# A change to a kernel

A Trainium2 kernel in Tile. Each change is traced through the code before it is run; then its result is given, and at the end why.

## The inputs

The reference program's inputs, by name, type and shape:

~~~text
L0_attn_hidden_states: float32 [2, 1024, 256]
L0_attn_Wqkv_w: float32 [4096, 256]
L0_attn_Wqkv_b: float32 [4096]
L0_attn_lambda_q1: float32 [128]
L0_attn_lambda_k1: float32 [128]
L0_attn_lambda_q2: float32 [128]
L0_attn_lambda_k2: float32 [128]
L0_attn_subln_w: float32 [256]
L0_attn_out_w: float32 [256, 2048]
L0_attn_out_b: float32 [256]
L0_ffn_W1: float32 [1024, 256]
L0_ffn_W2: float32 [256, 1024]
L0_ffn_W3: float32 [1024, 256]
L1_attn_Wq: float32 [256, 256]
L1_attn_bq: float32 [256]
L1_attn_Wk: float32 [256, 256]
L1_attn_bk: float32 [256]
L1_attn_Wv: float32 [256, 256]
L1_attn_bv: float32 [256]
L1_attn_Wo: float32 [256, 256]
L1_attn_bo: float32 [256]
L1_ffn_w12: float32 [8, 256, 256]
L1_ffn_w3: float32 [8, 256, 128]
L1_ffn_router_w: float32 [8, 256]
L1_ffn_expert_bias: float32 [8]
L1_ffn_sw1: float32 [1024, 256]
L1_ffn_sw2: float32 [1024, 256]
L1_ffn_sw3: float32 [256, 1024]
~~~

## The kernel

This version passes the check below. Parts that the changes do not touch are left out, as marked.

~~~python
# ... lines 1 to 12 stand in the diff
PSUM = bass.MemoryType.PSUM
P = 128
B, S, D = 2, 1024, 256
NT = B * S
NCH = NT // P
NB = NT // 512
CB = S // P
EPS = 1e-5
NEG = -1.0e30
G = 4
HD = 128
LAMBDA_INIT = 0.8 - 0.6 * math.exp(-0.3 * 1)
QSCALE = HD ** -0.5
FF = 1024
# ... lines 27 to 46 stand in the diff
        nc.sync.dma_start(out=xc, in_=t["x"][c * P : (c + 1) * P, :])
# ... lines 48 to 64 stand in the diff
    def load(pool, shape, src, name, tag=None, bufs=None):
        w = pool.tile(shape, F32, tag=tag or name, name=name, bufs=bufs)
        nc.sync.dma_start(out=w, in_=src)
        return w
    def rsqrt(dst, src, scale, n):
        nc.gpsimd.tensor_scalar(dst, src, scale, EPS, ALU.mult, ALU.add)
        nc.gpsimd.tensor_tensor(dst, dst, neg_half[:, :n], ALU.pow)
    def layernorm(xc, dst=None):
        st = small.tile([P, 6], F32, tag="ln_st", name="ln_st")
        nc.vector.bn_stats(st, xc)
        mv = small.tile([P, 2], F32, tag="ln_mv", name="ln_mv")
        nc.vector.bn_aggr(mv, st)
        rs = small.tile([P, 1], F32, tag="ln_rs", name="ln_rs")
        rsqrt(rs, mv[:, 1:2], 1.0, 1)
        nc.vector.tensor_scalar(
            xc if dst is None else dst, xc, mv[:, 0:1], rs, ALU.subtract, ALU.mult
        )
    def transposed(blk):
        xt = xtp.tile([P, 2, 512], F32, tag="xt", name=f"xt{blk}")
        for kc in range(2):
            pt = ps_bank("pxt")
            for c in range(4):
                nc.tensor.transpose(
                    pt[:, c * P : (c + 1) * P],
                    xs[blk * 4 + c][:, kc * P : (kc + 1) * P],
                    ident,
                )
            if kc == 0:
                nc.scalar.copy(xt[:, kc, :], pt)
            else:
                nc.vector.tensor_copy(xt[:, kc, :], pt)
        return xt
    def project(dst, w, cols, xt):
        for kc in range(2):
            nc.tensor.matmul(
# ... lines 100 to 105 stand in the diff
    wk = l0.enter_context(tc.tile_pool(name="wk", bufs=2))
    def load_group(g):
        return load(wgp, [P, 2, 1024], t["wqkv"][g], f"wg{g}", tag="wg")
    wg_next = load_group(0)
    bqk = load(l0c, [P, 24], t["bqk"], "bqk")
    bv = load(l0c, [P, 1024], t["bv"].partition_broadcast(P), "bv")
    lam4 = load(l0c, [P, 4, HD], t["lam"].partition_broadcast(P), "lam4")
    outw = load(l0c, [P, 16, D], t["outw"].rearrange("(c p) n -> p c n", p=P), "outw")
    sub = load(l0c, [P, 2], t["subln"], "sub")
    outb = load(const, [P, D], t["outb"].partition_broadcast(P), "outb")
    w1 = load(wf, [P, 2, FF], t["w1"].rearrange("(k p) f -> p k f", p=P), "w1", tag="wa")
    w3 = load(wf, [P, 2, FF], t["w3"].rearrange("(k p) f -> p k f", p=P), "w3", tag="wb")
    had = load(l0c, [P, P], t["had"], "had")
    bqs = l0c.tile([P, 16], F32, tag="bqs", name="bqs")
    nc.vector.tensor_scalar(bqs, bqk[:, :16], QSCALE, None, ALU.mult)
    lprod = l0c.tile([P, 2, HD], F32, tag="lprod", name="lprod")
    nc.vector.tensor_tensor(lprod, lam4[:, 0:2, :], lam4[:, 2:4, :], ALU.mult)
    lsum = l0c.tile([P, 2], F32, tag="lsum", name="lsum")
    nc.vector.tensor_reduce(lsum, lprod, AX.X, ALU.add)
    lexp = l0c.tile([P, 2], F32, tag="lexp", name="lexp")
    nc.scalar.activation(lexp, lsum, AF.Exp)
    neglam = l0c.tile([P, 1], F32, tag="neglam", name="neglam")
    nc.vector.scalar_tensor_tensor(
        neglam, lexp[:, 1:2], LAMBDA_INIT, lexp[:, 0:1], ALU.subtract, ALU.subtract
    )
    outw_v = outw.rearrange("p (h e) n -> p h e n", e=2)
    for e in range(2):
        nc.gpsimd.tensor_scalar(
            outw_v[:, :, e, :], outw_v[:, :, e, :], sub[:, e : e + 1],
            1.0 - LAMBDA_INIT, ALU.mult, ALU.mult,
        )
    xts = [transposed(blk) for blk in range(NB)]
    for c in range(NCH):
        nc.gpsimd.tensor_tensor(xs[c], xs[c], outb, ALU.add)
    def hadamard_w2():
        raw = qkv.tile([P, NF, D], F32, tag="q", name="w2raw", bufs=3)
        nc.sync.dma_start(out=raw, in_=t["w2"].rearrange("(c p) n -> p c n", p=P))
        tmp = qkv.tile([P, NF, D], F32, tag="q", name="w2tmp", bufs=3)
        dst = wf.tile([P, NF, D], F32, tag="wc", name="w2h")
        for f2 in range(NF // 2):
            pw = ps_bank("pw2")
# ... lines 147 to 154 left out
        src, to = tmp, dst
        for h in (1, 2, 4):
# ... lines 157 to 160 left out
            src, to = to, src
        return dst
    def l0_project(g, b, wg):
        qs = []
        for hh in range(2):
            q = qkv.tile([P, 2, S], F32, tag="q", name=f"q{g}{b}{hh}", bufs=3)
            for m in range(2):
                i = 2 * hh + m
                for n in range(2):
                    pq = ps_bank("pq")
                    project(pq, wg, bass.ts(i, P), xts[2 * b + n])
                    nc.scalar.activation(
                        q[:, m, n * 512 : (n + 1) * 512], pq, AF.Identity,
                        bias=bqs[:, 4 * g + i : 4 * g + i + 1], scale=QSCALE,
                    )
            qs.append(q)
        k = qkv.tile([P, 2, S], F32, tag="k", name=f"k{g}{b}")
        for m in range(2):
            for n in range(2):
                pk = ps_bank("pk")
                project(pk, wg, bass.ds(512 + m * P, P), xts[2 * b + n])
                j = 16 + 2 * g + m
                nc.vector.tensor_scalar(
                    k[:, m, n * 512 : (n + 1) * 512], pk, bqk[:, j : j + 1], None, ALU.add
                )
        v = qkv.tile([P, CB, D], F32, tag="v", name=f"v{g}{b}")
        for c in range(CB):
            pv = ps_bank("pv")
            xt = xts[2 * b + c // 4]
            for kc in range(2):
                nc.tensor.matmul(
                    pv[:, :D], lhsT=xt[:, kc, bass.ts(c % 4, P)],
                    rhs=wg[:, kc, 768:1024], start=kc == 0, stop=kc == 1,
                )
            nc.vector.tensor_tensor(
                v[:, c, :], pv[:, :D], bv[:, g * D : (g + 1) * D], ALU.add
            )
        return qs, k, v
    def l0_scores(q, k, qi, hh, r1):
        w = (qi + 1) * P
        es = []
        ssum = small.tile([P, 2], F32, tag="ssum", name="ssum")
        for m in range(2):
            sc = ps_wide("sc")
            scf = sc.rearrange("p a n -> p (a n)")
            for k0 in range(0, w, 512):
                k1 = min(k0 + 512, w)
                nc.tensor.matmul(
                    scf[:, k0:k1], lhsT=q[:, m, bass.ts(qi, P)], rhs=k[:, m, k0:k1],
# ... lines 210 to 216 stand in the diff
            e = wk.tile([P, S], F32, tag=f"e{m}", name=f"e{m}")
            nc.scalar.activation(
                e[:, :w], scf[:, :w], AF.Exp, bias=nm, accum_out=ssum[:, m : m + 1]
            )
            es.append(e)
        rr = small.tile([P, 2], F32, tag="rr", name="rr")
        nc.vector.reciprocal(rr, ssum)
        cf = small.tile([P, 1], F32, tag="cf", name="cf")
        nc.vector.tensor_scalar(
            cf, ssum[:, 0:1], neglam, rr[:, 1:2], ALU.mult, ALU.mult
        )
        nc.vector.tensor_copy(r1[:, hh : hh + 1], rr[:, 0:1])
        nc.vector.scalar_tensor_tensor(
            es[0][:, :w], es[1][:, :w], cf, es[0][:, :w], ALU.mult, ALU.add
        )
        return es[0]
    def l0_values(p, v, qi, hh, po):
        pT = wk.tile([P, S], F32, tag="pT", name="pT")
        for k0 in range(0, qi + 1, 4):
            n = min(4, qi + 1 - k0)
            pt = ps_bank("ppt")
            for i in range(n):
                nc.tensor.transpose(pt[:, bass.ts(i, P)], p[:, bass.ts(k0 + i, P)], ident)
            if k0 == 0:
                nc.scalar.copy(pT[:, : n * P], pt[:, : n * P])
            else:
                nc.vector.tensor_copy(pT[:, k0 * P : (k0 + n) * P], pt[:, : n * P])
        for kc in range(qi + 1):
            nc.tensor.matmul(
                po[:, hh * D : (hh + 1) * D], lhsT=pT[:, bass.ts(kc, P)], rhs=v[:, kc, :],
                start=kc == 0, stop=kc == qi,
            )
    def l0_out(g, c, po, r1):
        ss = small.tile([P, 2], F32, tag="ss", name="ss")
        sq = wk.tile([P, D], F32, tag="sq", name="sq")
        for hh in range(2):
            nc.scalar.activation(
                sq, po[:, hh * D : (hh + 1) * D], AF.Square,
                scale=r1[:, hh : hh + 1], accum_out=ss[:, hh : hh + 1],
            )
        rs = small.tile([P, 2], F32, tag="rs", name="rs")
        rsqrt(rs, ss, 1.0 / D, 2)
        nc.gpsimd.tensor_tensor(rs, rs, r1, ALU.mult)
        on = wk.tile([P, 4, P], F32, tag="on", name="on")
# ... lines 261 to 265 left out
        pt = ps_bank("pot")
        for i in range(4):
            nc.tensor.transpose(pt[:, bass.ts(i, P)], on[:, i, :], ident)
        oT = wk.tile([P, 4, P], F32, tag="oT", name="oT")
        nc.scalar.copy(oT.rearrange("p c n -> p (c n)"), pt)
        py = ps_bank("py")
        for i in range(4):
            nc.tensor.matmul(
                py[:, :D], lhsT=oT[:, i, :], rhs=outw[:, 4 * g + i, :],
                start=i == 0, stop=i == 3,
            )
        nc.vector.tensor_tensor(xs[c], xs[c], py[:, :D], ALU.add)
        if g == G - 1:
            layernorm(xs[c])
    values, outs = deque(), deque()
    w2h = None
    for g in range(G):
# ... lines 283 to 285 left out
        for b in range(B):
            if g == 1 and b == 0:
                w2h = hadamard_w2()
            qs, k, v = l0_project(g, b, wg)
            for qi in range(CB):
                r1 = small.tile([P, 2], F32, tag="r1", name="r1")
                hold = {}
                for hh in range(2):
                    p = l0_scores(qs[hh], k, qi, hh, r1)
                    if values:
                        values.popleft()()
                    if outs and hh == 1:
                        outs.popleft()()
                    def step(p=p, v=v, qi=qi, hh=hh, hold=hold, g=g, b=b, r1=r1):
                        if hh == 0:
                            hold["po"] = ps_bank("po")
                        l0_values(p, v, qi, hh, hold["po"])
                        if hh == 1:
                            outs.append(lambda: l0_out(g, b * CB + qi, hold["po"], r1))
                    values.append(step)
    while values:
        values.popleft()()
    while outs:
        outs.popleft()()
    l0.close()
    wl = ctx.enter_context(tc.tile_pool(name="wl", bufs=1))
    wq = load(wl, [P, 2, 512], t["wq"].rearrange("(k p) f -> p k f", p=P), "wq")
    wkk = load(wl, [P, 2, 512], t["wk"].rearrange("(k p) f -> p k f", p=P), "wkk")
    wv = load(wl, [P, 2, D], t["wv"].rearrange("(k p) f -> p k f", p=P), "wv")
# ... lines 315 to 330 stand in the diff
            sg = wp.tile([P, 512], F32, tag="sg", name="sg")
# ... lines 332 to 529 stand in the diff
            allow_small_or_imprecise_dtypes=True,
        )
        def route(xt):
            def tl(name, n=E):
                return small.tile([P, 4, n], F32, tag="rt_" + name, name="rt_" + name, bufs=2)
            def wide(a):
                return a.to_broadcast([P, 4, E])
            pr = ps_bank("pr")
            prv = pr[:, : 4 * E].rearrange("p (c e) -> p c e", e=E)
            for c in range(4):
                for kc in range(2):
                    nc.tensor.matmul(
                        prv[:, c, :], lhsT=xt[:, kc, bass.ts(c, P)], rhs=wr[:, kc, :],
                        start=kc == 0, stop=kc == 1,
                    )
            sc = tl("sc")
            nc.scalar.activation(sc, prv, AF.Sigmoid)
            sel = tl("sel")
            nc.vector.tensor_tensor(
                sel, sc, be.unsqueeze(1).to_broadcast([P, 4, E]), ALU.add
            )
            picked = []
            for i in range(2):
                mx = tl(f"mx{i}", 1)
                nc.vector.tensor_reduce(mx, sel, AX.X, ALU.max)
                cand = tl(f"cand{i}")
                nc.vector.tensor_tensor(cand, sel, wide(mx), ALU.is_equal)
                nc.vector.tensor_tensor(cand, cand, rank, ALU.mult)
                first = tl(f"first{i}", 1)
                nc.vector.tensor_reduce(first, cand, AX.X, ALU.max)
                oh = tl(f"oh{i}")
                nc.vector.tensor_tensor(oh, cand, wide(first), ALU.is_equal)
                picked.append(oh)
                if i == 0:
                    nc.vector.scalar_tensor_tensor(
                        sel, oh, -3.0e38, sel, ALU.mult, ALU.add
                    )
            comb = tl("comb")
            nc.vector.tensor_tensor(comb, picked[0], picked[1], ALU.add)
            nc.vector.tensor_tensor(comb, comb, sc, ALU.mult)
            tot = tl("tot", 1)
            nc.vector.tensor_reduce(tot, comb, AX.X, ALU.add)
            nc.vector.tensor_scalar(tot, tot, 1e-9, None, ALU.add)
            nc.vector.reciprocal(tot, tot)
            nc.vector.tensor_tensor(comb, comb, wide(tot), ALU.mult)
            return comb
        def f1_down(blk, hS, hR, comb):
            for c in range(4):
                xc = xs[4 * blk + c]
                po = ps_bank("pd1")
                for f in range(NF):
                    nc.tensor.matmul(
                        po[:, :D], lhsT=hS[:, f, bass.ts(c, P)], rhs=sw3[:, f, :],
                        start=f == 0, stop=f == NF - 1,
                    )
                nc.vector.tensor_tensor(xc, xc, po[:, :D], ALU.add)
                for e2 in range(E // 2):
                    pe = ps_bank("pe1")
                    for i in range(2):
                        nc.tensor.matmul(
                            pe[:, i * D : (i + 1) * D],
                            lhsT=hR[:, 2 * e2 + i, bass.ts(c, P)], rhs=we3[:, 2 * e2 + i, :],
                            start=True, stop=True,
                        )
                    for i in range(2):
                        e = 2 * e2 + i
                        nc.vector.scalar_tensor_tensor(
                            xc, pe[:, i * D : (i + 1) * D], comb[:, c, e : e + 1], xc,
                            ALU.mult, ALU.add,
                        )
                y = wp.tile([P, D], F32, tag="y", name="y")
                layernorm(xc, y)
                c0 = (4 * blk + c) * P
                nc.sync.dma_start(out=out[c0 : c0 + P, :], in_=y)
        prev = None
# ... lines 605 to 617 stand in the diff
        f1_down(*prev)
def _arrays(i):
    import numpy as np
    a = {k: np.asarray(v) for k, v in i.items()}
    f = np.float32
    w = a["L0_attn_Wqkv_w"]
    groups = []
    for g in range(G):
        rows = np.concatenate(
            [
                w[g * 512 : (g + 1) * 512],
                w[2048 + g * 256 : 2048 + (g + 1) * 256],
                w[3072 + g * 256 : 3072 + (g + 1) * 256],
            ]
        )
        groups.append(rows.T.reshape(2, P, 1024).transpose(1, 0, 2))
    bias = a["L0_attn_Wqkv_b"]
    had = np.ones((1, 1), f)
# ... lines 636 to 655 stand in the diff
        "bqk": bias[:3072].reshape(24, P).T,
        "bv": bias[3072:],
        "lam": np.stack(
            [a["L0_attn_lambda_" + n] for n in ("q1", "q2", "k1", "k2")]
        ),
        "outw": a["L0_attn_out_w"].T,
        "outb": a["L0_attn_out_b"],
        "subln": a["L0_attn_subln_w"].reshape(2, P).T,
        "w1": a["L0_ffn_W1"].T,
# ... lines 665 to 677 stand in the diff
        "we3": a["L1_ffn_w3"].transpose(0, 2, 1).reshape(E * P, D),
        "wr": a["L1_ffn_router_w"].T,
        "be": a["L1_ffn_expert_bias"],
        "sw1": a["L1_ffn_sw1"].T,
        "sw2": a["L1_ffn_sw2"].T,
        "sw3": a["L1_ffn_sw3"].T,
    }
    return {k: np.ascontiguousarray(v) for k, v in d.items()}
def kernel(**inputs):
    import concourse.bacc as _bacc
    import concourse.tile as _tile
    from concourse.bass_utils import run_bass_kernel_spmd as _run
    nc = _bacc.Bacc("TRN2", target_bir_lowering=False, num_devices=1)
    arrays, args = {}, {}
    for name, a in _arrays(inputs).items():
        arrays[f"in_{name}_dram"] = a
        args[name] = nc.dram_tensor(
            f"in_{name}_dram", a.shape, mybir.dt.from_np(a.dtype), kind="ExternalInput"
        ).ap()
    out = nc.dram_tensor("out_dram", (NT, D), F32, kind="ExternalOutput").ap()
    with _tile.TileContext(nc) as tc:
        block_kernel(tc, args, out)
    r = _run(nc, [arrays], core_ids=[0])
    return r.results[0]["out_dram"].reshape(B, S, D)
~~~

## The check

Each version is built for the chip and then run in the instruction-level simulator with its race detector on. The run must end, and the outputs must be finite and agree with the reference within bounds. A version can fail by a data race, a semaphore race, a deadlock, NaN or inf, wrong values, a read of memory that it has not written, or a refusal by the build. The simulator fills memory that was never written with NaN and refuses most reads of bytes that still belong to an earlier tile. Tile gives a tile its slot at its first write; tiles of one tag take their slots in the order in which the code first writes them, while other ready work may be reordered; a deadlock over slots is found when the kernel is built. The race detector takes semaphore waits and drains, with what follows from them, as order. Queue order serves between TensorE's matmuls and transposes, except in the row-tile case below; on another engine it does not order a compute instruction's write after an earlier compute instruction's read, whatever the distance. It also counts as data races, when nothing orders them, two engines on one PSUM bank and 32-partition quadrant, reads included; two matmuls from different row tiles of one tiling mode into one bank and quadrant; and two Pool instructions in which different Q7 cores both read or both write the same 16 partitions, the cores being counted from each operand's start partition. A wait on an engine's compute instruction covers its earlier compute instructions. Most reads of SBUF or PSUM bytes last written under another tensor's name are refused, padding included.

## Change 1, to the kernel above

~~~diff
--- before.py
+++ after.py
@@ -1,12 +1,14 @@
 import math
 from collections import deque
 from contextlib import ExitStack
+from functools import partial
 import concourse.bass as bass
 import concourse.tile as tile
 from concourse import mybir
 from concourse.masks import make_identity
 from concourse._compat import with_exitstack
 F32 = mybir.dt.float32
+F32R = mybir.dt.float32r
 AF = mybir.ActivationFunctionType
 ALU = mybir.AluOpType
 AX = mybir.AxisListType
@@ -27,20 +29,36 @@
 NF = FF // P
 NH, DH = 16, 16
 NTL = 4
+RD = 4 * DH
+RS = RD + 2
+RM = RS + 2
 E = 8
+def spread(main, *others):
+    n = len(main)
+    done = [0] * len(others)
+    for i, step in enumerate(main):
+        step()
+        for j, o in enumerate(others):
+            want = (i + 1) * len(o) // n
+            while done[j] < want:
+                o[done[j]]()
+                done[j] += 1
 @with_exitstack
 def block_kernel(ctx: ExitStack, tc: tile.TileContext, t: dict, out: bass.AP):
     nc = tc.nc
     const = ctx.enter_context(tc.tile_pool(name="const", bufs=1))
     xpool = ctx.enter_context(tc.tile_pool(name="xpool", bufs=1))
-    xtp = ctx.enter_context(tc.tile_pool(name="xtp", bufs=5))
+    xtp = ctx.enter_context(tc.tile_pool(name="xtp", bufs=4))
     small = ctx.enter_context(tc.tile_pool(name="small", bufs=4))
     wf = ctx.enter_context(tc.tile_pool(name="wf", bufs=1))
-    ps = ctx.enter_context(tc.tile_pool(name="ps", bufs=2, space=PSUM))
+    psum = {}
+    def banks(stack, name, wide):
+        pool = stack.enter_context(tc.tile_pool(name=name, bufs=1, space=PSUM))
+        psum.update(pool=pool, wide=wide, bank=8 - 2 * wide)
     def ps_wide(name):
-        return ps.tile([P, 2, 512], F32, tag="s", name=name, bufs=2)
+        return psum["pool"].tile([P, 2, 512], F32, tag="s", name=name, bufs=psum["wide"])
     def ps_bank(name):
-        return ps.tile([P, 512], F32, tag="m", name=name, bufs=4)
+        return psum["pool"].tile([P, 512], F32, tag="m", name=name, bufs=psum["bank"])
     xs = []
     for c in range(NCH):
         xc = xpool.tile([P, D], F32, tag=f"x{c}", name=f"x{c}")
@@ -48,17 +66,17 @@
         xs.append(xc)
     ident = const.tile([P, P], F32, tag="ident", name="ident")
     make_identity(nc, ident)
-    mask_qk = const.tile([P, 2, P], F32, tag="mask_qk", name="mask_qk")
+    mask_qk = const.tile([P, P], F32, tag="mask_qk", name="mask_qk")
     nc.gpsimd.memset(mask_qk, 0.0)
     nc.gpsimd.affine_select(
         out=mask_qk, in_=mask_qk, compare_op=ALU.is_ge, fill=NEG, base=0,
-        pattern=[[0, 2], [-1, P]], channel_multiplier=1,
+        pattern=[[-1, P]], channel_multiplier=1,
     )
-    mask_kq = const.tile([P, 2, P], F32, tag="mask_kq", name="mask_kq")
+    mask_kq = const.tile([P, P], F32, tag="mask_kq", name="mask_kq")
     nc.gpsimd.memset(mask_kq, 0.0)
     nc.gpsimd.affine_select(
         out=mask_kq, in_=mask_kq, compare_op=ALU.is_ge, fill=NEG, base=0,
-        pattern=[[0, 2], [1, P]], channel_multiplier=-1,
+        pattern=[[1, P]], channel_multiplier=-1,
     )
     neg_half = const.tile([P, 2], F32, tag="neg_half", name="neg_half")
     nc.gpsimd.memset(neg_half, -0.5)
@@ -100,6 +118,7 @@
                 dst, lhsT=w[:, kc, cols], rhs=xt[:, kc, :], start=kc == 0, stop=kc == 1
             )
     l0 = ExitStack()
+    banks(l0, "ps0", 2)
     wgp = l0.enter_context(tc.tile_pool(name="wgp", bufs=2))
     l0c = l0.enter_context(tc.tile_pool(name="l0c", bufs=1))
     qkv = l0.enter_context(tc.tile_pool(name="qkv", bufs=2))
@@ -210,7 +229,7 @@
                     start=True, stop=True,
                 )
             nc.vector.tensor_tensor(
-                scf[:, w - P : w], scf[:, w - P : w], mask_qk[:, 0, :], ALU.add
+                scf[:, w - P : w], scf[:, w - P : w], mask_qk, ALU.add
             )
             nm = small.tile([P, 1], F32, tag="nm", name="nm")
             nc.vector.tensor_reduce(nm, scf[:, :w], AX.X, ALU.max, negate=True)
@@ -315,16 +334,14 @@
     wo = load(wl, [P, 2, D], t["wo"].rearrange("(k p) f -> p k f", p=P), "wo")
     bq1 = load(wl, [P, NTL], t["bq1"], "bq1")
     bk1 = load(wl, [P, NTL], t["bk1"], "bk1")
-    slope = load(wl, [P, NTL], t["slope"], "slope")
+    slope = load(wl, [P, 1], t["slope"], "slope")
+    sgn = load(wl, [P, 4], t["sgn"], "sgn")
     bv1 = load(wl, [P, D], t["bv1"].partition_broadcast(P), "bv1")
     bo1 = load(wl, [P, D], t["bo1"].partition_broadcast(P), "bo1")
-    w12 = load(wl, [P, 2, E * D], t["w12"].rearrange("(k p) f -> p k f", p=P), "w12")
-    we3 = load(wl, [P, E, D], t["we3"].rearrange("(e p) n -> p e n", p=P), "we3")
     wr = load(wl, [P, 2, E], t["wr"].rearrange("(k p) e -> p k e", p=P), "wr")
     be = load(wl, [P, E], t["be"].partition_broadcast(P), "be")
-    def gated(hp, wp, tag, n, wa, cols_a, wb, cols_b, xt):
-        hT = hp.tile([P, n, 512], F32, tag=tag, name=tag)
-        for f in range(n):
+    def gated(wp, hT, wa, cols_a, wb, cols_b, xt):
+        def step(f):
             pg = ps_wide("pg")
             project(pg[:, 0, :], wa, cols_a(f), xt)
             project(pg[:, 1, :], wb, cols_b(f), xt)
@@ -332,198 +349,288 @@
             nc.scalar.activation(sg, pg[:, 0, :], AF.Sigmoid)
             nc.vector.tensor_tensor(sg, sg, pg[:, 0, :], ALU.mult)
             nc.vector.tensor_tensor(hT[:, f, :], sg, pg[:, 1, :], ALU.mult)
-        return hT
-    with tc.tile_pool(name="h0p", bufs=2) as hp, tc.tile_pool(name="f0p", bufs=3) as wp:
-        def f0_down(blk, hT):
-            for c in range(4):
-                po = ps_bank("pd")
-                for f in range(NF):
+        return [partial(step, f) for f in range(hT.shape[1])]
+    mid = ExitStack()
+    big = mid.enter_context(tc.tile_pool(name="big", bufs=3))
+    banks(mid, "ps1", 3)
+    l1c = mid.enter_context(tc.tile_pool(name="l1c", bufs=1))
+    w1p = mid.enter_context(tc.tile_pool(name="w1p", bufs=2))
+    identr = l1c.tile([P, P], F32R, tag="identr", name="identr")
+    nc.vector.tensor_copy(identr, ident)
+    maskr = l1c.tile([P, P], F32R, tag="maskr", name="maskr")
+    nc.vector.tensor_copy(maskr, mask_kq)
+    va = l1c.tile([P, CB, NH, 32], F32, tag="va", name="va")
+    nc.gpsimd.memset(va, 0.0)
+    nc.gpsimd.memset(va[:, :, :, DH : DH + 1], 1.0)
+    osb = l1c.tile([P, CB, D], F32, tag="osb", name="osb")
+    def parts(f, sg):
+        hi = w1p.tile([P, S], F32R, tag="hi", name="hi", bufs=1)
+        nc.scalar.activation(hi, f, AF.Identity, scale=sg[:, 0:1])
+        nc.gpsimd.tensor_scalar(f, f, sg[:, 1:2], None, ALU.mult)
+        nc.gpsimd.tensor_tensor(f.bitcast(F32R), f, hi.bitcast(F32), ALU.add)
+    al = l1c.tile([P, S], F32, tag="al", name="al")
+    nc.gpsimd.iota(
+        al, pattern=[[1, S]], base=-(S - 1), channel_multiplier=0,
+        allow_small_or_imprecise_dtypes=True,
+    )
+    nc.gpsimd.tensor_scalar(al, al, slope, None, ALU.mult)
+    parts(al, sgn[:, 2:4])
+    def f0_gated(blk, to):
+        xt = transposed(blk)
+        hT = big.tile([P, NF, 512], F32, tag="big", name=f"h{blk}")
+        to.append(hT)
+        return gated(
+            w1p, hT, w1, lambda f: bass.ts(f, P), w3, lambda f: bass.ts(f, P), xt
+        )
+    def f0_down(blk, hT):
+        def step(c):
+            po = ps_bank("pd")
+            for f in range(NF):
+                nc.tensor.matmul(
+                    po[:, :D], lhsT=hT[:, f, bass.ts(c, P)], rhs=w2h[:, f, :],
+                    start=f == 0, stop=f == NF - 1,
+                )
+            xc = xs[4 * blk + c]
+            nc.vector.tensor_tensor(xc, xc, po[:, :D], ALU.add)
+            layernorm(xc)
+        return [partial(step, c) for c in range(4)]
+    def l1_begin(b, xt2):
+        def turn(n):
+            xt2.append(transposed(2 * b + n))
+            for c in range(4 * n, 4 * n + 4):
+                nc.gpsimd.tensor_tensor(xs[b * CB + c], xs[b * CB + c], bo1, ALU.add)
+        return [partial(turn, n) for n in range(2)]
+    def l1_values(xt2):
+        def step(c):
+            pv = ps_bank("pv1")
+            for kc in range(2):
+                nc.tensor.matmul(
+                    pv[:, :D], lhsT=xt2[c // 4][:, kc, bass.ts(c % 4, P)],
+                    rhs=wv[:, kc, :], start=kc == 0, stop=kc == 1,
+                )
+            nc.vector.tensor_tensor(
+                va[:, c, :, :DH],
+                pv[:, :D].rearrange("p (h e) -> p h e", e=DH),
+                bv1.rearrange("p (h e) -> p h e", e=DH),
+                ALU.add,
+            )
+        return [partial(step, c) for c in range(CB)]
+    def l1_project(tl, xt2, qk):
+        def side(i):
+            w, bias = ((wq, bq1), (wkk, bk1))[i]
+            f = w1p.tile([P, S], F32, tag="f", name="f", bufs=3)
+            qk.append(f)
+            for n in range(2):
+                pq = ps_bank("pq1")
+                project(pq, w, bass.ts(tl, P), xt2[n])
+                nc.vector.tensor_scalar(
+                    f[:, n * 512 : (n + 1) * 512], pq, bias[:, tl : tl + 1],
+                    (DH ** -0.5, 1.0)[i], ALU.add, ALU.mult,
+                )
+            parts(f, sgn[:, 0:2])
+        return [partial(side, 0), partial(side, 1)]
+    def l1_stack(u, qk, st):
+        def begin():
+            t_ = big.tile([P, 2, 2, S], F32R, tag="big", name=f"qk{u}")
+            nc.gpsimd.memset(t_[RD : RD + 32, :, :, :].bitcast(F32), 1.0)
+            st.extend([t_[:, 0, :, :], t_[:, 1, :, :]])
+        def head(j):
+            r = 64 * (u % 2) + 32 * j
+            h2 = 2 * (2 * (u % (2 * NTL)) + j)
+            for i, to, src, at, n in (
+                (0, 0, qk[0], r, 32), (0, 32, qk[0], r + DH, DH), (0, 32 + DH, qk[0], r, DH),
+                (1, 0, qk[1], r, 32), (1, 32, qk[1], r, 32), (1, RD, al, h2, 2),
+            ):
+                nc.sync.dma_start(
+                    out=st[i][to : to + n, j, :].bitcast(F32), in_=src[at : at + n, :]
+                )
+        return [begin, partial(head, 0), partial(head, 1)]
+    def l1_maxima(st):
+        mx = small.tile([P, CB, 2], F32, tag="mx", name="mx", bufs=2)
+        mp = small.tile([P, CB, 2, 2], F32, tag="mp", name="mp", bufs=2)
+        steps = []
+        def chunk(qi, k0, halves):
+            w = (qi + 1) * P
+            k1 = min(k0 + 512, w)
+            sc = ps_wide("sm")
+            for j in range(2):
+                nc.tensor.matmul(
+                    sc[:, j, : k1 - k0], lhsT=st[0][:RS, j, bass.ts(qi, P)],
+                    rhs=st[1][:RS, j, k0:k1], start=True, stop=True,
+                )
+            if k1 == w:
+                d = sc[:, :, k1 - k0 - P : k1 - k0]
+                nc.vector.tensor_tensor(
+                    d, d, mask_qk.unsqueeze(1).to_broadcast([P, 2, P]), ALU.add
+                )
+            to = mx[:, qi, :]
+            if w > 512:
+                to = small.tile([P, 2], F32, tag=f"mx{k0}", name="mxp")
+                halves.append(to)
+            nc.vector.tensor_reduce(
+                to.unsqueeze(2), sc[:, :, : k1 - k0], AX.X, ALU.max, negate=True
+            )
+            if len(halves) == 2:
+                nc.vector.tensor_tensor(mx[:, qi, :], halves[0], halves[1], ALU.min)
+        for qi in range(CB):
+            halves = []
+            for k0 in range(0, (qi + 1) * P, 512):
+                steps.append(partial(chunk, qi, k0, halves))
+        def end(half):
+            h4 = slice(4 * half, 4 * half + 4)
+            nc.vector.tensor_copy(mp[:, h4, :, 0].bitcast(F32R), mx[:, h4, :])
+            nc.vector.tensor_tensor(
+                mp[:, h4, :, 1], mx[:, h4, :], mp[:, h4, :, 0], ALU.subtract
+            )
+            pm = ps_bank("pm")
+            for i in range(4):
+                nc.tensor.transpose(
+                    pm[:4, bass.ts(i, P)],
+                    mp[:, 4 * half + i, :, :].rearrange("p j e -> p (j e)"), ident,
+                )
+            mT = w1p.tile([4, 512], F32, tag="mT", name="mT")
+            nc.scalar.copy(mT, pm[:4, :])
+            for j in range(2):
+                nc.scalar.dma_start(
+                    out=st[0][RS:RM, j, half * 512 : (half + 1) * 512].bitcast(F32),
+                    in_=mT[2 * j : 2 * j + 2, :],
+                )
+        return steps[:4] + [partial(end, 0)] + steps[4:] + [partial(end, 1)]
+    late = deque()
+    def l1_attend(u, st, hold):
+        h0 = 2 * (u % (2 * NTL))
+        r0 = 64 * (u % 2)
+        steps = []
+        def scores(qb, kc, pes):
+            q0 = max(kc * P, qb * 512)
+            w = (qb + 1) * 512 - q0
+            sc = ps_wide("sk")
+            for j in range(2):
+                nc.tensor.matmul(
+                    sc[:, j, :w], lhsT=st[1][:RM, j, bass.ts(kc, P)],
+                    rhs=st[0][:RM, j, q0 : q0 + w], start=True, stop=kc < 4 * qb,
+                )
+                if kc >= 4 * qb:
                     nc.tensor.matmul(
-                        po[:, :D], lhsT=hT[:, f, bass.ts(c, P)], rhs=w2h[:, f, :],
-                        start=f == 0, stop=f == NF - 1,
+                        sc[:, j, :P], lhsT=identr, rhs=maskr, start=False, stop=True
                     )
-                xc = xs[4 * blk + c]
-                nc.vector.tensor_tensor(xc, xc, po[:, :D], ALU.add)
-                layernorm(xc)
-        prev = None
-        for blk in range(NB):
-            xt = transposed(blk)
-            hT = gated(
-                hp, wp, "h", NF, w1, lambda f: bass.ts(f, P), w3, lambda f: bass.ts(f, P), xt
-            )
-            if prev is not None:
-                f0_down(*prev)
-            prev = (blk, hT)
-        f0_down(*prev)
-    sw1 = load(wf, [P, 2, FF], t["sw1"].rearrange("(k p) f -> p k f", p=P), "sw1", tag="wa")
-    sw2 = load(wf, [P, 2, FF], t["sw2"].rearrange("(k p) f -> p k f", p=P), "sw2", tag="wb")
-    sw3 = load(wf, [P, NF, D], t["sw3"].rearrange("(c p) n -> p c n", p=P), "sw3", tag="wc")
-    with ExitStack() as l1:
-        l1c = l1.enter_context(tc.tile_pool(name="l1c", bufs=1))
-        qk1 = l1.enter_context(tc.tile_pool(name="qk1", bufs=3))
-        w1p = l1.enter_context(tc.tile_pool(name="w1p", bufs=2))
-        pos = l1c.tile([P, S], F32, tag="pos", name="pos")
-        nc.gpsimd.iota(
-            pos, pattern=[[1, S]], base=-(S - 1), channel_multiplier=0,
-            allow_small_or_imprecise_dtypes=True,
-        )
-        va = l1c.tile([P, CB, NH, 32], F32, tag="va", name="va")
-        nc.gpsimd.memset(va, 0.0)
-        nc.gpsimd.memset(va[:, :, :, DH : DH + 1], 1.0)
-        mps = []
-        for i in range(2):
-            mp = l1c.tile([P, CB, 4, 32], F32, tag=f"mp{i}", name=f"mp{i}")
-            nc.gpsimd.memset(mp, 0.0)
-            mps.append(mp)
-        def l1_project(b, tl, xt2):
-            q = qk1.tile([P, S], F32, tag="q1", name=f"q1_{b}{tl}")
-            k = qk1.tile([P, S], F32, tag="k1", name=f"k1_{b}{tl}")
-            al = w1p.tile([P, S], F32, tag="al", name="al")
-            nc.vector.tensor_scalar(
-                al, pos, slope[:, tl : tl + 1], bk1[:, tl : tl + 1], ALU.mult, ALU.add
-            )
-            for n in range(2):
-                cols = slice(n * 512, (n + 1) * 512)
-                pq = ps_bank("pq1")
-                project(pq, wq, bass.ts(tl, P), xt2[n])
-                nc.vector.tensor_scalar(
-                    q[:, cols], pq, bq1[:, tl : tl + 1], DH ** -0.5, ALU.add, ALU.mult
-                )
-                pk = ps_bank("pk1")
-                project(pk, wkk, bass.ts(tl, P), xt2[n])
-                nc.vector.tensor_tensor(k[:, cols], al[:, cols], pk, ALU.add)
-            return q, k
-        def l1_maxima(q, k, mp):
-            for half in range(2):
-                for qi in range(4 * half, 4 * half + 4):
-                    w = (qi + 1) * P
-                    parts = []
-                    for jp in range(2):
-                        dst = mp[:, qi, 2 * jp : 2 * jp + 2, DH + 1 : DH + 2]
-                        for k0 in range(0, w, 512):
-                            k1 = min(k0 + 512, w)
-                            sc = ps_wide("sm")
-                            for jj in range(2):
-                                r = slice(32 * (2 * jp + jj), 32 * (2 * jp + jj) + 32)
-                                nc.tensor.matmul(
-                                    sc[:, jj, : k1 - k0], lhsT=q[r, bass.ts(qi, P)],
-                                    rhs=k[r, k0:k1], start=True, stop=True,
-                                )
-                            if k1 == w:
-                                d = sc[:, :, k1 - k0 - P : k1 - k0]
-                                nc.vector.tensor_tensor(d, d, mask_qk, ALU.add)
-                            if w <= 512:
-                                to = dst
-                            else:
-                                to = small.tile([P, 2, 1], F32, tag=f"mx{k0}", name="mx")
-                                parts.append(to)
-                            nc.vector.tensor_reduce(
-                                to, sc[:, :, : k1 - k0], AX.X, ALU.max, negate=True
-                            )
-                        if w > 512:
-                            nc.vector.tensor_tensor(dst, parts[-2], parts[-1], ALU.min)
-                pm = ps_bank("pm")
-                for i in range(4):
-                    nc.tensor.transpose(
-                        pm[:, bass.ts(i, P)],
-                        mp[:, 4 * half + i, :, :].rearrange("p j e -> p (j e)"), ident,
+            pe = w1p.tile([P, 2, 512], F32, tag="pe", name="pe", bufs=4)
+            nc.scalar.activation(pe[:, :, :w], sc[:, :, :w], AF.Exp)
+            pes.append((kc, w, pe))
+            if kc % 2:
+                late.append(partial(values, qb, pes))
+                if len(late) > 1:
+                    late.popleft()()
+        def values(qb, pes):
+            if pes[0][0] == 0:
+                hold["po"] = ps_bank("po1")
+            for kc, w, pe in pes:
+                for j in range(2):
+                    r = r0 + 32 * j
+                    nc.tensor.matmul(
+                        hold["po"][r : r + 32, 512 - w :],
+                        lhsT=va[:, kc, h0 + j, :], rhs=pe[:, j, :w],
+                        start=kc == 0, stop=kc == 4 * qb + 3,
                     )
-                cols = slice(half * 512, (half + 1) * 512)
-                nc.vector.tensor_tensor(q[:, cols], q[:, cols], pm, ALU.add)
-        def l1_attend(tl, q, k, osb):
-            for qb in range(2):
-                po = ps_bank("po1")
-                nk = 4 * qb + 4
-                late = deque()
-                for kc in range(nk):
-                    q0 = max(kc * P, qb * 512)
-                    w = (qb + 1) * 512 - q0
-                    for jp in range(2):
-                        sc = ps_wide("sk")
-                        for jj in range(2):
-                            r = slice(32 * (2 * jp + jj), 32 * (2 * jp + jj) + 32)
-                            nc.tensor.matmul(
-                                sc[:, jj, :w], lhsT=k[r, bass.ts(kc, P)],
-                                rhs=q[r, q0 : q0 + w], start=True, stop=True,
-                            )
-                        if kc >= 4 * qb:
-                            nc.vector.tensor_tensor(
-                                sc[:, :, :P], sc[:, :, :P], mask_kq, ALU.add
-                            )
-                        pe = w1p.tile([P, 2, 512], F32, tag="pe", name="pe", bufs=3)
-                        nc.scalar.activation(pe[:, :, :w], sc[:, :, :w], AF.Exp)
-                        def av(pe=pe, kc=kc, jp=jp, w=w):
-                            for jj in range(2):
-                                j = 2 * jp + jj
-                                nc.tensor.matmul(
-                                    po[32 * j : 32 * j + 32, 512 - w :],
-                                    lhsT=va[:, kc, 4 * tl + j, :], rhs=pe[:, jj, :w],
-                                    start=kc == 0, stop=kc == nk - 1,
-                                )
-                        late.append(av)
-                        if len(late) > 1:
-                            late.popleft()()
-                while late:
-                    late.popleft()()
-                oT = w1p.tile([P, 512], F32, tag="oT1", name="oT1")
-                nc.scalar.copy(oT, po)
-                pt = ps_bank("pt1")
-                for i in range(4):
-                    nc.tensor.transpose(pt[:, bass.ts(i, P)], oT[:, bass.ts(i, P)], ident)
-                pv = pt.rearrange("p (a e) -> p a e", e=32)
-                rd = small.tile([P, 16, 1], F32, tag="rd", name="rd")
-                nc.vector.reciprocal(rd, pv[:, :, DH : DH + 1])
-                for i in range(4):
-                    nc.vector.tensor_tensor(
-                        osb[:, 4 * qb + i, tl * 64 : tl * 64 + 64].rearrange(
-                            "p (j e) -> p j e", e=DH
-                        ),
-                        pv[:, 4 * i : 4 * i + 4, :DH],
-                        rd[:, 4 * i : 4 * i + 4, :].to_broadcast([P, 4, DH]),
-                        ALU.mult,
-                    )
-        def l1_out(c, osb, i):
+            if kc == 4 * qb + 3:
+                if u % 2 == 0 and qb == 0:
+                    hold["oT"] = w1p.tile([P, 2, 512], F32, tag="oT1", name="oT1", bufs=1)
+                nc.scalar.copy(
+                    hold["oT"][r0 : r0 + 64, qb, :], hold["po"][r0 : r0 + 64, :]
+                )
+                if u % 2:
+                    late.append(partial(out, qb))
+        def out(qb):
+            pt = ps_bank("pt1")
+            for i in range(4):
+                nc.tensor.transpose(
+                    pt[:, bass.ts(i, P)], hold["oT"][:, qb, bass.ts(i, P)], ident
+                )
+            pv = pt.rearrange("p (a e) -> p a e", e=32)
+            rd = small.tile([P, 16, 1], F32, tag="rd", name="rd")
+            nc.vector.reciprocal(rd, pv[:, :, DH : DH + 1])
+            c0 = (h0 - 2) * DH
+            for i in range(4):
+                nc.vector.tensor_tensor(
+                    osb[:, 4 * qb + i, c0 : c0 + 64].rearrange("p (j e) -> p j e", e=DH),
+                    pv[:, 4 * i : 4 * i + 4, :DH],
+                    rd[:, 4 * i : 4 * i + 4, :].to_broadcast([P, 4, DH]),
+                    ALU.mult,
+                )
+        for qb in range(2):
+            for kc in range(4 * qb + 4):
+                if kc % 2 == 0:
+                    pes = []
+                steps.append(partial(scores, qb, kc, pes))
+        return steps
+    def l1_out(b):
+        def step(i):
+            xc = xs[b * CB + i]
             pt = ps_bank("pto")
             for kc in range(2):
                 nc.tensor.transpose(pt[:, bass.ts(kc, P)], osb[:, i, bass.ts(kc, P)], ident)
-            aT = w1p.tile([P, 2, P], F32, tag="aT", name="aT")
+            aT = w1p.tile([P, 2, P], F32, tag="aT", name="aT", bufs=1)
             nc.scalar.copy(aT.rearrange("p c n -> p (c n)"), pt[:, :D])
             py = ps_bank("py1")
             for kc in range(2):
                 nc.tensor.matmul(
                     py[:, :D], lhsT=aT[:, kc, :], rhs=wo[:, kc, :], start=kc == 0, stop=kc == 1
                 )
-            nc.vector.tensor_tensor(xs[c], xs[c], py[:, :D], ALU.add)
-            layernorm(xs[c])
-        for b in range(B):
-            xt2 = [transposed(2 * b + n) for n in range(2)]
-            for c in range(CB):
-                nc.gpsimd.tensor_tensor(xs[b * CB + c], xs[b * CB + c], bo1, ALU.add)
-            for c in range(CB):
-                pv = ps_bank("pv1")
-                for kc in range(2):
-                    nc.tensor.matmul(
-                        pv[:, :D], lhsT=xt2[c // 4][:, kc, bass.ts(c % 4, P)],
-                        rhs=wv[:, kc, :], start=kc == 0, stop=kc == 1,
-                    )
-                nc.vector.tensor_tensor(
-                    va[:, c, :, :DH],
-                    pv[:, :D].rearrange("p (h e) -> p h e", e=DH),
-                    bv1.rearrange("p (h e) -> p h e", e=DH),
-                    ALU.add,
-                )
-            osb = w1p.tile([P, CB, D], F32, tag="osb", name="osb", bufs=1)
-            prev = None
-            for tl in range(NTL):
-                q, k = l1_project(b, tl, xt2)
-                l1_maxima(q, k, mps[tl % 2])
-                if prev is not None:
-                    l1_attend(*prev, osb)
-                prev = (tl, q, k)
-            l1_attend(*prev, osb)
-            for c in range(CB):
-                l1_out(b * CB + c, osb, c)
-    with tc.tile_pool(name="h1p", bufs=2) as hp, tc.tile_pool(name="f1p", bufs=3) as wp:
+            nc.vector.tensor_tensor(xc, xc, py[:, :D], ALU.add)
+            layernorm(xc)
+        return [partial(step, i) for i in range(CB)]
+    NU = 2 * 2 * NTL
+    xt2 = [[], []]
+    st = [[] for _ in range(NU)]
+    qk = [[] for _ in range(NU // 2)]
+    hold = [{} for _ in range(NU // 2)]
+    hs = []
+    for blk in range(NB):
+        main = f0_gated(blk, hs)
+        beside = []
+        if blk:
+            beside.append(f0_down(blk - 1, hs[blk - 1]))
+        if blk == 3:
+            beside.append(
+                l1_begin(0, xt2[0]) + l1_project(0, xt2[0], qk[0])
+                + l1_stack(0, qk[0], st[0])
+            )
+        spread(main, *beside)
+    spread(f0_down(NB - 1, hs[NB - 1]), l1_values(xt2[0]), l1_stack(1, qk[0], st[1]))
+    sw1 = load(wf, [P, 2, FF], t["sw1"].rearrange("(k p) f -> p k f", p=P), "sw1", tag="wa")
+    sw2 = load(wf, [P, 2, FF], t["sw2"].rearrange("(k p) f -> p k f", p=P), "sw2", tag="wb")
+    sw3 = load(wf, [P, NF, D], t["sw3"].rearrange("(c p) n -> p c n", p=P), "sw3", tag="wc")
+    spread(l1_maxima(st[0]))
+    for u in range(NU):
+        b, up = divmod(u, 2 * NTL)
+        beside = []
+        if u + 1 < NU:
+            beside.append(l1_maxima(st[u + 1]))
+        if up == 0 and b:
+            beside.append(l1_out(b - 1))
+        nxt = []
+        if u % 2 == 0 and u + 2 < NU:
+            t2 = u // 2 + 1
+            b2 = t2 // NTL
+            if not xt2[b2]:
+                nxt += l1_begin(b2, xt2[b2])
+            nxt += l1_project(t2 % NTL, xt2[b2], qk[t2])
+        if u + 2 < NU:
+            nxt += l1_stack(u + 2, qk[u // 2 + 1], st[u + 2])
+        beside.append(nxt)
+        if up == 0 and b:
+            spread(l1_values(xt2[b]))
+        spread(l1_attend(u, st[u], hold[u // 2]), *beside)
+    while late:
+        late.popleft()()
+    spread(l1_out(B - 1))
+    mid.close()
+    with ExitStack() as f1:
+        banks(f1, "ps2", 2)
+        hp = f1.enter_context(tc.tile_pool(name="h1p", bufs=2))
+        wp = f1.enter_context(tc.tile_pool(name="f1p", bufs=3))
+        w12 = load(wp, [P, 2, E * D], t["w12"].rearrange("(k p) f -> p k f", p=P), "w12", bufs=1)
+        we3 = load(wp, [P, E, D], t["we3"].rearrange("(e p) n -> p e n", p=P), "we3", bufs=1)
         rank = wp.tile([P, 4, E], F32, tag="rank", name="rank", bufs=1)
         nc.gpsimd.iota(
             rank, pattern=[[0, 4], [-1, E]], base=E, channel_multiplier=0,
@@ -605,13 +712,15 @@
         for blk in range(NB):
             xt = transposed(blk)
             comb = route(xt)
-            hS = gated(
-                hp, wp, "hs", NF, sw1, lambda f: bass.ts(f, P), sw2, lambda f: bass.ts(f, P), xt
-            )
-            hR = gated(
-                hp, wp, "hr", E, w12, lambda f: bass.ds(f * D, P),
+            hS = hp.tile([P, NF, 512], F32, tag="hs", name="hs")
+            spread(gated(
+                wp, hS, sw1, lambda f: bass.ts(f, P), sw2, lambda f: bass.ts(f, P), xt
+            ))
+            hR = hp.tile([P, E, 512], F32, tag="hr", name="hr")
+            spread(gated(
+                wp, hR, w12, lambda f: bass.ds(f * D, P),
                 w12, lambda f: bass.ds(f * D + P, P), xt,
-            )
+            ))
             if prev is not None:
                 f1_down(*prev)
             prev = (blk, hS, hR, comb)
@@ -636,20 +745,19 @@
     while had.shape[0] < P:
         had = np.block([[had, had], [had, -had]]).astype(f)
     had = had * f(1.0 / np.sqrt(FF))
-    def padded(m):
-        p = np.zeros((D, NH, 32), f)
-        p[:, :, :DH] = m.reshape(D, NH, DH)
-        return p.reshape(D, NH * 32)
-    def rows(v, at=None, value=0.0):
-        p = np.zeros((NTL, 4, 32), f)
-        p[:, :, :DH] = v.reshape(NTL, 4, DH)
-        if at is not None:
-            p[:, :, at] = value
-        return p.reshape(NTL, P).T
+    def twice(m):
+        m = m.reshape(-1, NH, 1, DH)
+        return np.concatenate([m, m], axis=2).reshape(-1, NH * 32)
+    def rows(v):
+        return twice(v.reshape(1, -1)).reshape(NTL, P).T
     start = 2 ** (-(2 ** (-(math.log2(NH) - 3))))
     slopes = np.array([start * start**h for h in range(NH)], dtype=f)
-    slope = np.zeros((NTL, 4, 32), f)
-    slope[:, :, DH] = slopes.reshape(NTL, 4)
+    slope = np.zeros((P, 1), f)
+    slope[: 2 * NH, 0] = np.repeat(slopes, 2)
+    sgn = np.zeros((P, 4), f)
+    for c, low in ((0, np.arange(P) % 32 >= DH), (2, np.arange(P) % 2 == 1)):
+        sgn[:, c] = np.where(low, -1.0, 1.0)
+        sgn[:, c + 1] = low
     d = {
         "x": a["L0_attn_hidden_states"].reshape(NT, D),
         "wqkv": np.stack(groups),
@@ -665,13 +773,14 @@
         "w3": a["L0_ffn_W3"].T,
         "w2": a["L0_ffn_W2"].T,
         "had": had,
-        "wq": padded(a["L1_attn_Wq"]),
-        "wk": padded(a["L1_attn_Wk"]),
+        "wq": twice(a["L1_attn_Wq"]),
+        "wk": twice(a["L1_attn_Wk"]),
         "wv": a["L1_attn_Wv"],
         "wo": a["L1_attn_Wo"],
-        "bq1": rows(a["L1_attn_bq"], DH, DH**0.5),
-        "bk1": rows(a["L1_attn_bk"], DH + 1, 1.0),
-        "slope": slope.reshape(NTL, P).T,
+        "bq1": rows(a["L1_attn_bq"]),
+        "bk1": rows(a["L1_attn_bk"]),
+        "slope": slope,
+        "sgn": sgn,
         "bv1": a["L1_attn_bv"],
         "bo1": a["L1_attn_bo"],
         "w12": a["L1_ffn_w12"].reshape(E * D, D).T,
~~~

### Trace

1. The diff, hunk by hunk.
   - Imports, `F32R`, and `RD=64`, `RS=66`, `RM=68`; `spread` interleaves lists of steps.
   - `xtp` drops to 4 slots; PSUM pools become per phase: tag "s" has `wide` two-bank slots, tag "m" has `8 - 2*wide` one-bank slots.
   - The masks lose their middle dim; `l0` opens "ps0" with wide=2.
   - `l0_scores` uses `mask_qk` directly.
   - `slope` becomes [P,1]; `sgn` is new; `w12` and `we3` move to the last phase; `gated` returns steps.
   - The middle phase gets `big` (3 slots), "ps1" (wide=3), `l1c`, `w1p`, split F32R operands, units of two heads, and a shared deque `late`.
   - The last phase opens "ps2" and uses `spread`.
   - Host arrays: `twice`, `rows`, `slope`, `sgn`.

2. PSUM size: ps0 and ps2 take 2×2+4 = 8 banks; ps1 takes 3×2+2 = 8 banks. All fit. SBUF in the middle phase is about 195 KiB plus roughly 4 KiB in `small`: wf 24, xpool 16, xtp 16, const 2.5, wl 14.3, big 48, l1c 29, w1p 45. The Trainium skill puts about 208 KiB at the kernel's disposal, so space closes.

3. Are the split operands right? `sgn[:, 0]` is -1 on the second 16 rows of each 32, so `hi` is ±round(f); f is then zeroed on the first copy and kept on the second, and adding `hi` gives [hi, lo]. The DMAs build q as hi, lo, lo, hi and k as hi, lo, hi, lo, so all four products appear. Rows 64:66 are ones on q and `al` on k. Rows 66:68 are -max on q and ones on k, from `memset(t_[RD : RD + 32...], 1.0)`. Every row under 68 is written before it is read.

4. Does `big` with 3 slots hold? At blk 3, h2, h3 and qk0 are live; afterwards h3, qk0, qk1. At u=0 it is qk0, qk1, qk2. At u=1, qk3 replaces qk0, whose scores were all issued at u=0. Closed.

5. Does `f` with 3 slots hold? qk[0] is fully read by `l1_stack(1, ...)` before the loop, and at u=0 qk[1] takes two new tiles. Closed, as is `xt`: xt2[0] reuses the slots of f0 blocks 0 and 1.

6. The `late` queue. Quoted: `late.append(partial(values, qb, pes))`, `if len(late) > 1: late.popleft()()`, and in `values`, `if u % 2: late.append(partial(out, qb))`. Each pair of key chunks appends one entry and pops one. An `out` is appended as an extra. Does the length stay bounded? Six pairs run per unit: two for qb=0, four for qb=1.
   - u=0 ends with one entry.
   - u=1 (a1..a6): a3 pops a2, which appends out: [a3, out]. a4 leaves [out, a4]; a5 leaves [a4, a5]; a6 leaves [a5, a6].
   - u=2 (b1..b6): b2 pops a6, which appends out: [b1, b2, out]. The unit ends at [b4, b5, b6].
   - u=3 (c): c5 pops c2, which appends out; it ends at [c4, c5, out, c6].
   - u=4 (d): d4 pops c6, which appends out, leaving [d1, d2, d3, d4, out]; d5 pops d1; d6 pops d2. It ends at [d3, d4, out, d5, d6].
   No other pop exists until the final `while late`, so the lag keeps growing by one per `out`.

7. What does the lag hold? `pe` has `bufs=4`, two pairs. At u=4, d3 and d4 fill all four slots once d1 and d2 have been consumed. d5's two `pe` tiles therefore need `values` of d3, which the code writes only at e1 in u=5. That alone is not a deadlock, since ready work may be hoisted. Can `values(d3)` be hoisted?

8. d3 is the first pair of qb=1, chunks 0 and 1, so it runs `hold["po"] = ps_bank("po1")` and makes the first write of a tag "m" tile. Tiles of that tag are first written in code order. Which "m" tiles precede it? `l1_maxima(st[5])` runs beside u=4 with 12 chunks and two ends, 14 steps over 12 main steps. After main step 11, `want` is 14, so chunk 12 and `end(1)` run there. `end(1)` takes `pm = ps_bank("pm")`, in code before e1 of u=5. So po1 of d3 must follow that `pm`.

9. What does that `pm` need? It transposes `mp`, made from `mx[:, 4:8, :]`, which includes the last chunk of qi=7. That chunk takes `ps_wide("sm")` in tag "s", coded after the `sk` tiles of d5 and d6 (main steps 8 to 11). Tag "s" has 3 slots. `sk` of d5a, d5b and d6a are freed only by `nc.scalar.activation(pe[...], sc[...], AF.Exp)`, which needs a `pe` slot.
   With d3 and d4 holding all four, those three `sk` tiles hold all three "s" slots. The sm tiles between them finish and release, but d6b and the last sm can get no slot.

10. The ring is: `pe` of d5a waits for `values(d3)`; its po1 waits for `pm` of `end(1)` in tag order; `pm` waits for the last `sm`; `sm` waits for an "s" slot; that slot waits for the Exp into `pe`. Could a spare slot break it? d4's `values` accumulate into the same po1 after d3, so they release nothing either. All earlier `pe` tiles are already consumed. The ring does not depend on engine timing.

11. A second place: at u=8, `spread(l1_values(xt2[b]))` overwrites `va` while batch 0 `values` are still queued, and `l1_out(0)` reads `osb` before the queued `out` of u=7 writes it. These would give wrong values or unwritten reads if the build got through.

12. Accumulation in `scores`: `identr`/`maskr` add to the first 128 columns of the same bank with start=False. Under the Trainium skill's PSUM page, set written-bits make this add, and `last_mm` has no effect. K=68 and K=128 both occupy the whole row tile. Closed.

13. Ranking: the slot ring of step 10 is certain and is met when slots are assigned, before any simulation. The faults of step 11 lie behind it. The forecast is a deadlock found at the build, around unit 4 of the second attention layer.

Verdict before the run: it deadlocks (chance of passing: 4 in 100).

### Result

The version deadlocked.

~~~text
DeadlockException: Deadlock detected!
Tile qk7_9324 (needed by I-9325, InstMemset from kernel.py::435) is waiting for a slot of tag 'big' of pool 'big' (bufs=3); all of that tag's slots are held by qk4_8719, qk5_8870, qk6_9177.
Tile oT1_9239 (needed by I-9240, InstTensorCopy from kernel.py::538) is waiting for a slot of tag 'oT1' (without tag= or offset=, a tile's tag is its name) of pool 'w1p' (bufs=1); all of that tag's slots are held by oT1_8710.
Tile pe_9184 (needed by I-9185, InstActivation from kernel.py::518) is waiting for a slot of tag 'pe' (without tag= or offset=, a tile's tag is its name) of pool 'w1p' (bufs=4); all of that tag's slots are held by pe_9096, pe_9125, pe_9153, pe_9163.
Tile sm_9223 (needed by I-9224, InstMatmult from kernel.py::457) is waiting for a slot of tag 's' of pool 'ps1' (bufs=3); all of that tag's slots are held by sk_9179, sk_9191, sk_9216.
If the tiles on a line above must be live at the same time, raise bufs= for their tag or give some of them another tag.
  line 807, in kernel: with _tile.TileContext(nc) as tc:
~~~

## Trying a fix

Steps 6 to 10 found it: `pe_9184` waits with all four `pe` slots held, `sm_9223` with three `sk` tiles in tag 's'; `oT1_9239` and `qk7_9324` queue behind. The pop must absorb each added `out`; step 11's batch change needs a drain before `l1_values`.

~~~diff
--- before.py
+++ after.py
@@ -520,5 +520,5 @@
             if kc % 2:
                 late.append(partial(values, qb, pes))
-                if len(late) > 1:
+                while len(late) > 1:
                     late.popleft()()
         def values(qb, pes):
@@ -620,4 +620,6 @@
         beside.append(nxt)
         if up == 0 and b:
+            while late:
+                late.popleft()()
             spread(l1_values(xt2[b]))
         spread(l1_attend(u, st[u], hold[u // 2]), *beside)
~~~

At most one entry stays queued, so two pairs fill `pe` exactly and the older pair's `values` is written before the next allocation. `po1` plus one passing tile fill tag 'm'; each `out` precedes the next `oT1`. The drain puts batch 0's last `values` before `va` is rewritten and its last `out` before `l1_out` reads `osb`. The remaining risk is a numerical or race fault in the new split operands, which the deadlock hid. Chance of passing: 85 in 100.

The patched version passed the check.

The run bears out the patch: the build places every slot and the check passes; the patched version was not run on a chip. The patch cures the fault. It gives up some lag: after a pop adds `out`, the new pair's `values` follows its own Exp at once, and the batch change empties the queue. The code supports the drain, but no run tested it alone.

## Why change 1 failed

The deciding rule is the check's statement that tiles of one tag are first written in code order: code written later may be hoisted to free a slot only where its own first writes do not stand, in their tag's order, behind work that waits for that slot. Before the change, `late` was local to each `qb` and emptied by its own `while late:`. The output transposes followed directly and never entered the queue, so no lag passed into the next half, unit or batch.

On a chip. The build stops while the instructions are being ordered, so no program exists and nothing reaches a chip.

The trace in hindsight. Steps 6 to 10 decided it: the queue count, the `pe` slots and the tag order. The ids, counted in code order, give the held `pe` tiles as d3 and d4.

Step 9 is borne out. `qk6_9177` is made after main step 7 of unit 4, so `sk_9179` is d5a, and the code between puts `sk_9191` at d5b and `sk_9216` at d6a. The waiting `sm_9223` is the first chunk of qi=7, one before the last chunk that the step speaks of.

Step 11's second fault, `l1_values` and `l1_out(0)` overtaking queued work, was not run by itself; the patched version drains `late` before `spread(l1_values(xt2[b]))`.

To carry over. When deferred work goes through a shared queue with one pop per push, count every push, including those made by popped entries, over several units, and compare the resulting lag with the slots of the tiles the queued work must free. A lag beyond those slots deadlocks only where the work that frees them cannot be hoisted, so check its place in the tag order too.
